# A change to a kernel

A Trainium2 kernel in Tile. Each change is traced through the code before it is run; then its result is given, and at the end why.

## The kernel

This version passes the check below. Lines that stand in the diff are not repeated here, as marked.

~~~python
import math
from contextlib import ExitStack
import concourse.bass as bass
import concourse.tile as tile
from concourse import mybir
from concourse.masks import make_identity
from concourse._compat import with_exitstack
F32 = mybir.dt.float32
AF = mybir.ActivationFunctionType
ALU = mybir.AluOpType
AX = mybir.AxisListType
P = 128
EPS = 1e-5
# ... lines 14 to 23 stand in the diff
    tc: tile.TileContext,
    x: bass.AP,
    norm_w: bass.AP,
    wa_t: bass.AP,
    wv_t: bass.AP,
    wo_t: bass.AP,
    rw_t: bass.AP,
    r_bias: bass.AP,
    gu_t: bass.AP,
    gu_bias: bass.AP,
    dn_t: bass.AP,
    dn_bias: bass.AP,
    c_in: bass.AP,
    w_mod: bass.AP,
    out: bass.AP,
):
    nc = tc.nc
# ... lines 41 to 87 stand in the diff
    nc.scalar.dma_start(rb_sb, r_bias.to_broadcast([P, E]))
    gub_sb = const.tile([P, E, 2 * IC], F32, name="gub_sb")
    nc.scalar.dma_start(gub_sb, gu_bias.rearrange("p (e j) -> p e j", e=E))
    dnb_sb = const.tile([E, D], F32, name="dnb_sb")
    nc.scalar.dma_start(dnb_sb, dn_bias)
    gu_sb = const.tile([P, E, 2 * I], F32, name="gu_sb")
    nc.scalar.dma_start(gu_sb, gu_t.rearrange("p (e j) -> p e j", e=E))
    dn_sb = const.tile([P, E * IC, D], F32, name="dn_sb")
# ... lines 96 to 428 stand in the diff
    from concourse.bass_utils import run_bass_kernel_spmd
    a = {n: np.asarray(v) for n, v in inputs.items()}
    E, I2, D = a["L0_ffn_gate_up_proj"].shape
# ... lines 432 to 438 stand in the diff
        "r_bias": a["L0_ffn_router_bias"].reshape(1, E),
        "gu_t": a["L0_ffn_gate_up_proj"].transpose(2, 0, 1).reshape(D, E * I2),
        "gu_bias": a["L0_ffn_gate_up_proj_bias"].reshape(E * I2 // 128, 128).T,
        "dn_t": a["L0_ffn_down_proj"].transpose(0, 2, 1),
        "dn_bias": a["L0_ffn_down_proj_bias"],
        "c": a["L0_c"],
        "w_mod": a["L0_wmod"],
    }
    nc = bacc.Bacc("TRN2", target_bir_lowering=False, num_devices=1)
    arrays, args = {}, []
    for name, v in laid.items():
        v = np.ascontiguousarray(v)
        arrays[f"in_{name}_dram"] = v
        args.append(
            nc.dram_tensor(f"in_{name}_dram", v.shape, mybir.dt.from_np(v.dtype), kind="ExternalInput").ap()
        )
    args.append(
        nc.dram_tensor("out_0_dram", laid["x"].shape, F32, kind="ExternalOutput").ap()
    )
    with tile.TileContext(nc) as tc:
        adaln_block_kernel(tc, *args)
    r = run_bass_kernel_spmd(nc, [arrays], core_ids=[0])
    return r.results[0]["out_0_dram"]
~~~

## The check

Each version is built for the chip and then run in the instruction-level simulator with its race detector on. The run must end, and the outputs must be finite and agree with the reference within bounds. A version can fail by a data race, a semaphore race, a deadlock, NaN or inf, wrong values, a read of memory that it has not written, or a refusal by the build. The simulator fills memory that was never written with NaN and refuses most reads of bytes that still belong to an earlier tile. Tile gives a tile its slot at its first write; tiles of one tag take their slots in the order in which the code first writes them, while other ready work may be reordered; a deadlock over slots is found when the kernel is built.

## Change 1, to the kernel above

~~~diff
--- before.py
+++ after.py
@@ -14,10 +14,7 @@
 ALPHA = 1.702
 LIMIT = 7.0
 TOP_K = 4
-SIG_MAX = 1.0 / (1.0 + math.exp(-ALPHA * LIMIT))
-def chain(*gens):
-    for g in gens:
-        yield from g
+SILU_MAX = ALPHA * LIMIT / (1.0 + math.exp(-ALPHA * LIMIT))
 @with_exitstack
 def adaln_block_kernel(
     ctx: ExitStack,
@@ -41,47 +38,55 @@
     B, T, D = x.shape
     H, M = 8, 16
     J = M + 1
-    NG = H * M
-    TT = P // B
-    NT = T // TT
-    KT = 4
-    NS = NT // KT
     E = rw_t.shape[1]
     I = dn_t.shape[1]
     IC = I // P
-    NW = KT * P
-    CHUNKS = [(0, 27), (27, 27), (54, 26), (80, 26), (106, 22)]
+    TQ = P // B
+    NCH = T // (2 * TQ)
+    CW = 2 * P
+    NP = NCH * TQ
+    NS = NCH // 2
+    NW = 2 * CW
+    GP = 2
+    GW = GP * B
+    NG = TQ // GP
     const = ctx.enter_context(tc.tile_pool(name="const", bufs=1))
-    sc_p = ctx.enter_context(tc.tile_pool(name="sc", bufs=2))
-    tile_p = ctx.enter_context(tc.tile_pool(name="tok", bufs=2))
-    scan_p = ctx.enter_context(tc.tile_pool(name="scan", bufs=3))
-    ffn_p = ctx.enter_context(tc.tile_pool(name="ffn", bufs=3))
+    xs_p = ctx.enter_context(tc.tile_pool(name="xs", bufs=9))
+    tok = ctx.enter_context(tc.tile_pool(name="tok", bufs=2))
+    lg_p = ctx.enter_context(tc.tile_pool(name="lg", bufs=3))
+    et_p = ctx.enter_context(tc.tile_pool(name="et", bufs=2))
+    scan_p = ctx.enter_context(tc.tile_pool(name="scan", bufs=2))
+    ffn_p = ctx.enter_context(tc.tile_pool(name="ffn", bufs=2))
     small = ctx.enter_context(tc.tile_pool(name="small", bufs=2))
+    dram = ctx.enter_context(tc.tile_pool(name="dram", bufs=2, space=bass.MemoryType.DRAM))
     PS = bass.MemoryType.PSUM
-    ps_gate = ctx.enter_context(tc.tile_pool(name="ps_gate", bufs=2, space=PS))
-    ps_gu = ctx.enter_context(tc.tile_pool(name="ps_gu", bufs=3, space=PS))
+    ps_s = ctx.enter_context(tc.tile_pool(name="ps_s", bufs=2, space=PS))
+    ps_mm = ctx.enter_context(tc.tile_pool(name="ps_mm", bufs=2, space=PS))
+    ps_gt = ctx.enter_context(tc.tile_pool(name="ps_gt", bufs=2, space=PS))
     ps_dn = ctx.enter_context(tc.tile_pool(name="ps_dn", bufs=1, space=PS))
-    ps_misc = ctx.enter_context(tc.tile_pool(name="ps_misc", bufs=2, space=PS))
+    ps_misc = ctx.enter_context(tc.tile_pool(name="ps_misc", bufs=1, space=PS))
     def misc_psum(name):
         return ps_misc.tile([P, 512], F32, tag="misc", name=name)
     c_sb = const.tile([B, D], F32, name="c_sb")
     nc.sync.dma_start(c_sb, c_in)
-    wmod_sb = const.tile([P, 6 * D], F32, name="wmod_sb")
+    wmod_sb = ffn_p.tile([P, 6 * D], F32, tag="wB", name="wmod_sb", bufs=1)
     nc.scalar.dma_start(wmod_sb, w_mod)
-    x_sb = const.tile([P, NT, D], F32, name="x_sb")
+    xs = {}
     def load_x(c):
-        nc.sync.dma_start(x_sb[:, c, :], x[:, c * TT : (c + 1) * TT, :])
-    for c in range(KT):
-        load_x(c)
-    wav = const.tile([P, NG * J + D], F32, name="wav")
-    nc.scalar.dma_start(wav[:, : NG * J], wa_t)
-    nc.scalar.dma_start(wav[:, NG * J :], wv_t)
+        xs[c] = xs_p.tile([P, 2, D], F32, tag="x", name=f"x{c}")
+        src = x.rearrange("b (c q k) d -> c k q b d", q=TQ, k=2)
+        for k in range(2):
+            nc.sync.dma_start(xs[c][:, k, :], src[c, k])
+    load_x(0)
+    load_x(1)
     nw_sb = const.tile([P, 1], F32, name="nw_sb")
     nc.sync.dma_start(nw_sb, norm_w)
+    wav = const.tile([P, (J + 1) * P], F32, name="wav")
+    nc.scalar.dma_start(wav[:, : J * P], wa_t)
+    nc.scalar.dma_start(wav[:, J * P :], wv_t)
+    load_x(2)
     wo_sb = const.tile([P, D], F32, name="wo_sb")
     nc.sync.dma_start(wo_sb, wo_t)
-    for c in range(KT, NT):
-        load_x(c)
     rw_sb = const.tile([P, E], F32, name="rw_sb")
     nc.scalar.dma_start(rw_sb, rw_t)
     rb_sb = const.tile([P, E], F32, name="rb_sb")
@@ -96,333 +101,470 @@
     nc.scalar.dma_start(dn_sb, dn_t.rearrange("e (ic p) d -> p (e ic) d", p=P))
     ident = const.tile([P, P], F32, name="ident")
     make_identity(nc, ident)
-    eps_sb = const.tile([P, 1], F32, name="eps_sb")
-    nc.gpsimd.memset(eps_sb, EPS)
-    state0 = const.tile([H * B, M], F32, name="state0")
+    same = const.tile([P, P], F32, name="same")
+    nc.gpsimd.memset(same, 1.0)
+    same3 = same.rearrange("p (h k) -> p h k", k=M)
+    nc.gpsimd.affine_select(
+        out=same3, in_=same3, compare_op=ALU.is_ge, fill=0.0, base=0,
+        pattern=[[-M, H], [0, M]], channel_multiplier=1,
+    )
+    nc.gpsimd.affine_select(
+        out=same3, in_=same3, compare_op=ALU.is_ge, fill=0.0, base=M - 1,
+        pattern=[[M, H], [0, M]], channel_multiplier=-1,
+    )
+    head = const.tile([H, P], F32, name="head")
+    nc.gpsimd.memset(head, 1.0)
+    head3 = head.rearrange("p (h k) -> p h k", k=M)
+    nc.gpsimd.affine_select(
+        out=head3, in_=head3, compare_op=ALU.is_equal, fill=0.0, base=0,
+        pattern=[[-1, H], [0, M]], channel_multiplier=1,
+    )
+    state0 = const.tile([P, B], F32, name="state0")
     nc.gpsimd.memset(state0, 0.0)
+    mhalf = const.tile([P, 2], F32, name="mhalf")
+    nc.gpsimd.memset(mhalf, -0.5)
     lower = const.tile([P, E, E], F32, name="lower")
     nc.gpsimd.memset(lower, 1.0)
     nc.gpsimd.affine_select(
         out=lower, in_=lower, compare_op=ALU.is_gt, fill=0.0, base=0,
         pattern=[[1, E], [-1, E]], channel_multiplier=0,
     )
+    mod = const.tile([P, 6, D], F32, name="mod")
+    def modulation():
+        sil = small.tile([B, D], F32, tag="sil", name="sil", bufs=1)
+        nc.scalar.activation(sil, c_sb, AF.Silu)
+        psil = misc_psum("psil")
+        nc.tensor.transpose(psil[:, :B], sil, ident[:B, :B])
+        silT = tok.tile([P, TQ, B], F32, tag="hn", name="silT")
+        nc.vector.tensor_copy(silT, psil[:, :B].unsqueeze(1).to_broadcast([P, TQ, B]))
+        for half in range(2):
+            pmod = misc_psum(f"pmod{half}")
+            nc.tensor.matmul(
+                pmod[:, : 3 * D],
+                silT.rearrange("p t b -> p (t b)"),
+                wmod_sb[:, half * 3 * D : (half + 1) * 3 * D],
+                start=True, stop=True,
+            )
+            m3 = mod[:, 3 * half : 3 * half + 3, :]
+            nc.scalar.copy(m3.rearrange("p a d -> p (a d)"), pmod[:, : 3 * D])
+            nc.vector.tensor_scalar(m3[:, 1, :], m3[:, 1, :], 1.0, None, ALU.add)
+            sgn = tok.tile([P, D], F32, tag="sgn", name=f"sgn{half}", bufs=1)
+            nc.vector.tensor_scalar(sgn, m3[:, 2, :], 0.0, 2.0, ALU.is_ge, ALU.mult)
+            mag = tok.tile([P, D], F32, tag="mag", name=f"mag{half}", bufs=1)
+            nc.vector.scalar_tensor_tensor(mag, m3[:, 2, :], -1.0, m3[:, 2, :], ALU.mult, ALU.max)
+            nc.vector.tensor_scalar(mag, mag, 0.25, None, ALU.max)
+            nc.vector.scalar_tensor_tensor(m3[:, 2, :], sgn, -1.0, mag, ALU.add, ALU.mult)
     ub1_sb = const.tile([P, E, IC], F32, name="ub1_sb")
-    nc.vector.tensor_scalar(ub1_sb, gub_sb[:, :, IC:], 1.0, None, ALU.add)
-    sig_c = const.tile([B, D], F32, name="sig_c")
-    nc.scalar.activation(sig_c, c_sb, AF.Sigmoid)
-    sil = const.tile([B, D], F32, name="sil")
-    nc.vector.tensor_tensor(sil, c_sb, sig_c, ALU.mult)
-    psil = misc_psum("psil")
-    nc.tensor.transpose(psil[:, :B], sil, ident[:B, :B])
-    silT = const.tile([P, B, TT], F32, name="silT")
-    nc.vector.tensor_copy(silT, psil[:, :B].unsqueeze(2).to_broadcast([P, B, TT]))
-    mod = const.tile([P, 6, D], F32, name="mod")
-    for half in range(2):
-        pmod = misc_psum(f"pmod{half}")
-        nc.tensor.matmul(
-            pmod[:, : 3 * D],
-            silT.rearrange("p b t -> p (b t)"),
-            wmod_sb[:, half * 3 * D : (half + 1) * 3 * D],
-            start=True, stop=True,
-        )
-        m3 = mod[:, 3 * half : 3 * half + 3, :]
-        nc.scalar.copy(m3.rearrange("p a d -> p (a d)"), pmod[:, : 3 * D])
-        nc.vector.tensor_scalar(m3[:, 1, :], m3[:, 1, :], 1.0, None, ALU.add)
-        sgn = const.tile([P, D], F32, name=f"sgn{half}")
-        nc.vector.tensor_scalar(sgn, m3[:, 2, :], 0.0, 2.0, ALU.is_ge, ALU.mult)
-        mag = const.tile([P, D], F32, name=f"mag{half}")
-        nc.vector.scalar_tensor_tensor(mag, m3[:, 2, :], -1.0, m3[:, 2, :], ALU.mult, ALU.max)
-        nc.vector.tensor_scalar(mag, mag, 0.25, None, ALU.max)
-        nc.vector.scalar_tensor_tensor(m3[:, 2, :], sgn, -1.0, mag, ALU.add, ALU.mult)
+    gb_sb = const.tile([P, E, IC], F32, name="gb_sb")
+    def biases():
+        nc.vector.tensor_scalar(ub1_sb, gub_sb[:, :, IC:], 1.0, None, ALU.add)
+        nc.vector.tensor_scalar(gb_sb, gub_sb[:, :, :IC], ALPHA, None, ALU.mult)
     def mod_row(i):
-        return mod[:, i, :].unsqueeze(1).to_broadcast([P, KT, D])
-    def layernorm(dst, src, scale_i, shift_i, tag):
-        mv = small.tile([P, KT, 2], F32, tag="mv" + tag, name="mv" + tag)
-        for k in range(KT):
+        return mod[:, i, :].unsqueeze(1).to_broadcast([P, 2, D])
+    todo = {}
+    def at(slot, fn, *args, o=5):
+        todo.setdefault((slot, o), []).append((fn, args))
+    def ln_stats(d, src, tag):
+        d["mv"] = small.tile([P, 2, 2], F32, tag="mv" + tag, name="mv" + tag)
+        for k in range(2):
             st = small.tile([P, 6], F32, tag="st" + tag, name="st" + tag)
             nc.vector.bn_stats(st, src[:, k, :])
-            nc.vector.bn_aggr(mv[:, k, :], st)
-        yield
-        rstd = small.tile([P, KT], F32, tag="rstd" + tag, name="rstd" + tag)
-        nc.scalar.activation(rstd, mv[:, :, 1], AF.Sqrt, bias=eps_sb)
-        yield
-        nc.vector.reciprocal(rstd, rstd)
-        for k in range(KT):
-            nc.vector.tensor_scalar(
-                dst[:, k, :], src[:, k, :], mv[:, k, 0:1], rstd[:, k : k + 1],
-                ALU.subtract, ALU.mult,
+            nc.vector.bn_aggr(d["mv"][:, k, :], st)
+        rs = small.tile([P, 2], F32, tag="rs" + tag, name="rs" + tag)
+        nc.gpsimd.tensor_scalar(rs, d["mv"][:, :, 1], EPS, None, ALU.add)
+        nc.gpsimd.tensor_tensor(rs, rs, mhalf, ALU.pow)
+        d["rs"] = rs
+    def ln_apply(d, dst, src, tag):
+        nm = small.tile([P, 2], F32, tag="nm" + tag, name="nm" + tag)
+        nc.vector.scalar_tensor_tensor(
+            nm, d["mv"][:, :, 0], -1.0, d["rs"], ALU.mult, ALU.mult
+        )
+        for k in range(2):
+            nc.scalar.activation(
+                dst[:, k, :], src[:, k, :], AF.Identity,
+                bias=nm[:, k : k + 1], scale=d["rs"][:, k : k + 1],
             )
-        nc.vector.tensor_tensor(dst, dst, mod_row(scale_i), ALU.mult)
-        nc.vector.tensor_tensor(dst, dst, mod_row(shift_i), ALU.add)
-    h_tiles = {}
-    g_tiles = {}
-    y_tiles = {}
-    r_tiles = {}
-    f_tiles = {}
-    def ln1(s):
-        h = sc_p.tile([P, KT, D], F32, tag="h", name=f"h{s}", bufs=3)
-        yield from layernorm(h, x_sb[:, s * KT : (s + 1) * KT, :], 1, 0, "a")
-        yield
-        ms = small.tile([P, KT], F32, tag="ms", name=f"ms{s}")
-        for k in range(KT):
-            sq = tile_p.tile([P, D], F32, tag="sq", name=f"sq{s}_{k}")
-            nc.scalar.activation(sq, h[:, k, :], AF.Square, accum_out=ms[:, k : k + 1])
-        rr = small.tile([P, KT], F32, tag="rr", name=f"rr{s}", bufs=3)
-        nc.scalar.activation(rr, ms, AF.Sqrt, bias=eps_sb, scale=1.0 / D)
-        yield
-        nc.vector.reciprocal(rr, rr)
-        h_tiles[s] = (h, rr)
-        yield
-    def gates(c):
-        h, rr = h_tiles[c // KT]
-        k = c % KT
-        hn = tile_p.tile([P, D], F32, tag="hn", name=f"hn{c}")
-        nc.scalar.activation(hn, h[:, k, :], AF.Copy, scale=rr[:, k : k + 1])
+    def ln_mod(dst, scale_i, shift_i):
+        nc.gpsimd.tensor_tensor(dst, dst, mod_row(scale_i), ALU.mult)
+        nc.gpsimd.tensor_tensor(dst, dst, mod_row(shift_i), ALU.add)
+    G = {}
+    def g_ln(c):
+        G[c] = g = {}
+        ln_stats(g, xs[c], "a")
+    def g_h(c):
+        g = G[c]
+        g["h"] = tok.tile([P, 2, D], F32, tag="h", name=f"h{c}")
+        ln_apply(g, g["h"], xs[c], "a")
+    def g_mod(c):
+        ln_mod(G[c]["h"], 1, 0)
+    def g_sq(c):
+        g = G[c]
+        ms = small.tile([P, 2], F32, tag="ms", name=f"ms{c}")
+        for k in range(2):
+            sq = tok.tile([P, D], F32, tag="sq", name=f"sq{c}_{k}", bufs=1)
+            nc.scalar.activation(sq, g["h"][:, k, :], AF.Square, accum_out=ms[:, k : k + 1])
+        rr = small.tile([P, 2], F32, tag="rr", name=f"rr{c}")
+        nc.gpsimd.tensor_scalar(rr, ms, 1.0 / D, EPS, ALU.mult, ALU.add)
+        nc.gpsimd.tensor_tensor(rr, rr, mhalf, ALU.pow)
+        g["rr"] = rr
+    def g_hn(c):
+        g = G[c]
+        g["hn"] = tok.tile([P, 2, D], F32, tag="hn", name=f"hn{c}")
+        for k in range(2):
+            nc.scalar.activation(
+                g["hn"][:, k, :], g["h"][:, k, :], AF.Copy, scale=g["rr"][:, k : k + 1]
+            )
+    def g_tr(c):
+        g = G[c]
         ph = misc_psum(f"ph{c}")
-        nc.tensor.transpose(ph[:, :P], hn, ident)
-        hnT = tile_p.tile([P, P], F32, tag="hnT", name=f"hnT{c}")
-        nc.scalar.activation(hnT, ph[:, :P], AF.Copy, scale=nw_sb)
-        ee = tile_p.tile([P, NG, J], F32, tag="ee", name=f"ee{c}")
-        mx = tile_p.tile([P, NG], F32, tag="mx", name=f"mx{c}")
-        v = tile_p.tile([P, NG], F32, tag="v", name=f"v{c}")
-        yield
-        for g0, n in CHUNKS:
-            last = g0 + n == NG
-            w = n * J + (D if last else 0)
-            pg = ps_gate.tile([P, 512], F32, tag="pg", name=f"pg{c}_{g0}")
+        for k in range(2):
+            nc.tensor.transpose(ph[:, k * P : (k + 1) * P], g["hn"][:, k, :], ident)
+        g["hnT"] = tok.tile([P, CW], F32, tag="hnT", name=f"hnT{c}")
+        nc.scalar.activation(g["hnT"], ph[:, :CW], AF.Copy, scale=nw_sb)
+    def g_xg(c):
+        g = G[c]
+        nc.gpsimd.tensor_tensor(g["h"], g["h"], mod_row(2), ALU.mult)
+        nc.gpsimd.tensor_tensor(xs[c], xs[c], g["h"], ALU.add)
+    def g_mm(c, b):
+        g = G[c]
+        if b == 0:
+            g["L"] = lg_p.tile([P, J + 1, CW], F32, tag="L", name=f"L{c}")
+        pg = ps_mm.tile([P, 2, CW], F32, tag="mm", name=f"pg{c}_{b}")
+        for jj in range(2):
+            j = 2 * b + jj
             nc.tensor.matmul(
-                pg[:, :w], hnT, wav[:, g0 * J : g0 * J + w], start=True, stop=True
+                pg[:, jj, :], wav[:, j * P : (j + 1) * P], g["hnT"], start=True, stop=True
             )
-            pg3 = pg[:, : n * J].rearrange("p (g j) -> p g j", j=J)
-            nc.scalar.copy(ee[:, g0 : g0 + n, :], pg3)
-            if last:
-                nc.scalar.copy(v, pg[:, n * J : w])
-            yield
-        nc.vector.tensor_reduce(mx, ee, AX.X, ALU.max)
-        yield
+        nc.scalar.copy(g["L"][:, 2 * b : 2 * b + 2, :], pg)
+    def half(p, i=None, n=1):
+        w = P // n
+        return slice(p * P + (i or 0) * w, p * P + ((i or 0) + 1) * w if i is not None else (p + 1) * P)
+    def g_max(c, p, i):
+        g = G[c]
+        if p == 0 and i == 0:
+            g["mx"] = tok.tile([P, CW], F32, tag="mx", name=f"mx{c}")
+        cols = half(p, i, 2)
+        nc.vector.tensor_reduce(
+            g["mx"][:, cols], g["L"][:, :J, cols].rearrange("p j t -> p t j"), AX.X, ALU.max
+        )
+    JP = [(0, 9), (9, J)]
+    def g_sub(c, p, i):
+        g = G[c]
+        j0, j1 = JP[i]
+        e = g["L"][:, j0:j1, half(p)]
         nc.gpsimd.tensor_tensor(
-            ee, ee, mx.unsqueeze(2).to_broadcast([P, NG, J]), ALU.subtract
-        )
-        yield
-        nc.scalar.activation(ee, ee, AF.Exp)
-        yield
-        z = tile_p.tile([P, NG], F32, tag="z", name=f"z{c}")
-        nc.vector.tensor_reduce(z, ee, AX.X, ALU.add)
+            e, e, g["mx"][:, half(p)].unsqueeze(1).to_broadcast([P, j1 - j0, P]), ALU.subtract
+        )
+    def g_exp(c, p):
+        e = G[c]["L"][:, :J, half(p)]
+        nc.scalar.activation(e, e, AF.Exp)
+    def g_sum(c, p, i):
+        g = G[c]
+        if p == 0 and i == 0:
+            g["z"] = tok.tile([P, CW], F32, tag="z", name=f"z{c}")
+        cols = half(p, i, 2)
+        nc.vector.tensor_reduce(
+            g["z"][:, cols], g["L"][:, :J, cols].rearrange("p j t -> p t j"), AX.X, ALU.add
+        )
+    def g_rec(c, p):
+        z = G[c]["z"][:, half(p)]
         nc.vector.reciprocal(z, z)
-        yield
-        g = scan_p.tile([H * B, TT, M, J], F32, tag="g", name=f"g{c}")
+    def g_norm(c, p, i):
+        g = G[c]
+        j0, j1 = JP[i]
+        e = g["L"][:, j0:j1, half(p)]
         nc.gpsimd.tensor_tensor(
-            ee, ee, z.unsqueeze(2).to_broadcast([P, NG, J]), ALU.mult
-        )
-        nc.gpsimd.tensor_tensor(ee[:, :, 0], ee[:, :, 0], v, ALU.mult)
-        for hh in range(H):
-            nc.sync.dma_start(
-                g[hh * B : (hh + 1) * B].rearrange("b t i j -> b t (i j)"),
-                ee[:, hh * M : (hh + 1) * M, :].rearrange("p i j -> p (i j)"),
+            e, e, g["z"][:, half(p)].unsqueeze(1).to_broadcast([P, j1 - j0, P]), ALU.mult
+        )
+        if i == 0:
+            u = g["L"][:, 0, half(p)]
+            nc.gpsimd.tensor_tensor(u, u, g["L"][:, J, half(p)], ALU.mult)
+    def g_et(c, i0, n):
+        g = G[c]
+        if i0 == 0:
+            g["U"] = et_p.tile([H, M, P], F32, tag="U", name=f"U{c}")
+            nc.sync.dma_start(g["U"], g["L"][:, 0, half(0)])
+            g["ET"] = et_p.tile([P, M, P], F32, tag="ET", name=f"ET{c}")
+        for i in range(i0, i0 + n):
+            nc.sync.dma_start(g["ET"][:, i, :], g["L"][i :: M, 1:J, half(0)])
+    S = {}
+    SV = {}
+    state = {"s": state0}
+    PR = {}
+    def s_u(gr):
+        c, r = divmod(gr, NG)
+        S[gr] = ps_s.tile([P, (M + 1) * GW], F32, tag="S", name=f"S{gr}")
+        nc.tensor.matmul(
+            S[gr][:, : M * GW].rearrange("p (i w) -> p i w", w=GW),
+            head, G[c]["U"][:, :, r * GW : (r + 1) * GW], start=True, stop=False,
+            skip_group_check=True,
+        )
+    def s_even(n):
+        c, q = divmod(n, TQ)
+        pr = scan_p.tile([P, M, B], F32, tag="pr", name=f"pr{n}", bufs=3)
+        nc.vector.tensor_tensor(
+            pr, G[c]["ET"][:, :, q * B : (q + 1) * B],
+            state["s"].unsqueeze(1).to_broadcast([P, M, B]), ALU.mult,
+        )
+        sl = n % GP
+        nc.tensor.matmul(
+            S[n // GP][:, : M * GW].rearrange("p (i w) -> p i w", w=GW)[:, :, sl * B : (sl + 1) * B],
+            same, pr, start=False, stop=True, skip_group_check=True,
+        )
+    def s_odd(n):
+        c, q = divmod(n, TQ)
+        sl = n % GP
+        bank = S[n // GP]
+        sm = bank[:, : M * GW].rearrange("p (i w) -> p i w", w=GW)[:, :, sl * B : (sl + 1) * B]
+        ed = G[c]["L"][:, :J, P + q * B : P + (q + 1) * B]
+        nc.vector.tensor_tensor(ed[:, 1:, :], ed[:, 1:, :], sm, ALU.mult)
+        s2 = bank[:, M * GW + sl * B : M * GW + (sl + 1) * B]
+        nc.vector.tensor_reduce(s2, ed.rearrange("p j b -> p b j"), AX.X, ALU.add)
+        state["s"] = s2
+    HG = NG // 2
+    def s_out(gr):
+        hc, r = divmod(gr, HG)
+        if r == 0:
+            SV[hc] = scan_p.tile([P, M + 1, HG * GW], F32, tag="SV", name=f"SV{hc}")
+        nc.scalar.copy(
+            SV[hc][:, :, r * GW : (r + 1) * GW],
+            S.pop(gr).rearrange("p (i w) -> p i w", w=GW),
+        )
+    A = {}
+    def a_y(c, hf):
+        if hf == 0:
+            A[c] = {
+                "yP": scan_p.tile([P, P], F32, tag="yP", name=f"yP{c}"),
+                "yD": scan_p.tile([P, P], F32, tag="yD", name=f"yD{c}"),
+            }
+        sv = SV.pop(2 * c + hf)
+        cols = slice(hf * P // 2, (hf + 1) * P // 2)
+        nc.sync.dma_start(A[c]["yP"][:, cols], sv[::M, :M, :])
+        nc.gpsimd.tensor_copy(A[c]["yD"][:, cols], sv[:, M, :])
+    def a_mm(c):
+        a = A[c]
+        a["po"] = misc_psum(f"po{c}")
+        for k, y in enumerate((a["yP"], a["yD"])):
+            nc.tensor.matmul(
+                a["po"][:, k * P : (k + 1) * P], y, wo_sb,
+                start=True, stop=True,
             )
-        g_tiles[c] = g
-        yield
-    def scan(c):
-        g = g_tiles.pop(c)
-        ys = scan_p.tile([H * B, TT, M], F32, tag="ys", name=f"ys{c}")
-        prev = state0 if c == 0 else y_tiles[c - 1][:, TT - 1, :]
-        for t in range(TT):
-            a = g[:, t, :, 1:]
-            nc.vector.tensor_tensor(
-                a, a, prev.unsqueeze(1).to_broadcast([H * B, M, M]), ALU.mult
-            )
-            nc.vector.tensor_reduce(ys[:, t, :], g[:, t, :, :], AX.X, ALU.add)
-            prev = ys[:, t, :]
-            yield
-        y_tiles[c] = ys
-    def attn_out(c):
-        s, k = c // KT, c % KT
-        ys = y_tiles[c]
-        yt = tile_p.tile([P, D], F32, tag="yt", name=f"yt{c}")
-        for hh in range(H):
-            nc.sync.dma_start(yt[:, hh * M : (hh + 1) * M], ys[hh * B : (hh + 1) * B])
-        yield
-        yield
-        py = misc_psum(f"py{c}")
-        nc.tensor.transpose(py[:, :P], yt, ident)
-        ytT = tile_p.tile([P, P], F32, tag="ytT", name=f"ytT{c}")
-        nc.scalar.copy(ytT, py[:, :P])
-        po = misc_psum(f"po{c}")
-        nc.tensor.matmul(po[:, :D], ytT, wo_sb, start=True, stop=True)
-        if k == 0:
-            r_tiles[s] = sc_p.tile([P, KT, D], F32, tag="r", name=f"r{s}")
-        yield
-        nc.vector.tensor_tensor(r_tiles[s][:, k, :], po[:, :D], h_tiles[s][0][:, k, :], ALU.add)
-        yield
-    def attn_post(s):
-        r = r_tiles.pop(s)
-        x1 = sc_p.tile([P, KT, D], F32, tag="x1", name=f"x1_{s}")
-        nc.vector.tensor_tensor(r, r, mod_row(2), ALU.mult)
-        nc.vector.tensor_tensor(x1, r, x_sb[:, s * KT : (s + 1) * KT, :], ALU.add)
-        h2 = sc_p.tile([P, KT, D], F32, tag="h2", name=f"h2_{s}")
-        yield from layernorm(h2, x1, 4, 3, "b")
-        ph = misc_psum(f"ph2_{s}")
-        for k in range(KT):
-            nc.tensor.transpose(ph[:, k * P : (k + 1) * P], h2[:, k, :], ident)
-        h2T = sc_p.tile([P, NW], F32, tag="h2T", name=f"h2T_{s}")
-        nc.scalar.copy(h2T, ph)
-        yield
+    def a_x1(c):
+        a = A[c]
+        t = tok.tile([P, 2, D], F32, tag="t", name=f"t{c}", bufs=1)
+        nc.vector.tensor_tensor(
+            t, a["po"][:, :CW].rearrange("p (k d) -> p k d", d=D), mod_row(2), ALU.mult
+        )
+        nc.gpsimd.tensor_tensor(xs[c], xs[c], t, ALU.add)
+    def a_ln(c):
+        ln_stats(A[c], xs[c], "b")
+    def a_h(c):
+        A[c]["h"] = tok.tile([P, 2, D], F32, tag="h2", name=f"h2_{c}", bufs=1)
+        ln_apply(A[c], A[c]["h"], xs[c], "b")
+    def a_mod(c):
+        ln_mod(A[c]["h"], 4, 3)
+    F = {}
+    def a_tr(c):
+        s, r = divmod(c, 2)
+        ph = misc_psum(f"ph2_{c}")
+        for k in range(2):
+            nc.tensor.transpose(ph[:, k * P : (k + 1) * P], A[c]["h"][:, k, :], ident)
+        if r == 0:
+            F[s] = {"h2T": ffn_p.tile([P, NW], F32, tag="h2T", name=f"h2T{s}")}
+        nc.scalar.copy(F[s]["h2T"][:, r * CW : (r + 1) * CW], ph[:, :CW])
+    KT = NW // P
+    def r_lg(s):
+        f = F[s]
         pr = misc_psum(f"pr{s}")
         for k in range(KT):
             nc.tensor.matmul(
-                pr[:, k * E : (k + 1) * E], h2T[:, k * P : (k + 1) * P], rw_sb,
+                pr[:, k * E : (k + 1) * E], f["h2T"][:, k * P : (k + 1) * P], rw_sb,
                 start=True, stop=True,
             )
-        lg = small.tile([P, KT, E], F32, tag="lg", name=f"lg{s}")
+        f["lg"] = lg = small.tile([P, KT, E], F32, tag="lg", name=f"lg{s}")
         nc.vector.tensor_tensor(
             lg, pr[:, : KT * E].rearrange("p (k e) -> p k e", e=E),
             rb_sb.unsqueeze(1).to_broadcast([P, KT, E]), ALU.add,
         )
         lmx = small.tile([P, KT], F32, tag="lmx", name=f"lmx{s}")
         nc.vector.tensor_reduce(lmx, lg, AX.X, ALU.max)
-        le = small.tile([P, KT, E], F32, tag="le", name=f"le{s}")
+        f["le"] = le = small.tile([P, KT, E], F32, tag="le", name=f"le{s}")
         nc.vector.tensor_tensor(
             le, lg, lmx.unsqueeze(2).to_broadcast([P, KT, E]), ALU.subtract
         )
+    def r_exp(s):
+        le = F[s]["le"]
         nc.scalar.activation(le, le, AF.Exp)
-        yield
-        other = lg.unsqueeze(2).to_broadcast([P, KT, E, E])
-        mine = lg.unsqueeze(3).to_broadcast([P, KT, E, E])
-        gt = small.tile([P, KT, E, E], F32, tag="gt", name=f"gt{s}")
+    def r_rank(s):
+        f = F[s]
+        other = f["lg"].unsqueeze(2).to_broadcast([P, KT, E, E])
+        mine = f["lg"].unsqueeze(3).to_broadcast([P, KT, E, E])
+        gt = small.tile([P, KT, E, E], F32, tag="gt", name=f"gt{s}", bufs=1)
         nc.vector.tensor_tensor(gt, other, mine, ALU.is_gt)
-        eq = small.tile([P, KT, E, E], F32, tag="eq", name=f"eq{s}")
+        eq = small.tile([P, KT, E, E], F32, tag="eq", name=f"eq{s}", bufs=1)
         nc.vector.tensor_tensor(eq, other, mine, ALU.is_equal)
         eqf = eq.rearrange("p k e f -> p k (e f)")
-        nc.vector.tensor_tensor(
+        nc.gpsimd.tensor_tensor(
             eqf, eqf,
             lower.rearrange("p e f -> p (e f)").unsqueeze(1).to_broadcast([P, KT, E * E]),
             ALU.mult,
         )
-        nc.vector.tensor_tensor(gt, gt, eq, ALU.add)
+        nc.gpsimd.tensor_tensor(gt, gt, eq, ALU.add)
+        f["gt"] = gt
+    def r_comb(s):
+        f = F[s]
         rank = small.tile([P, KT, E], F32, tag="rank", name=f"rank{s}")
-        nc.vector.tensor_reduce(rank, gt, AX.X, ALU.add)
-        yield
+        nc.vector.tensor_reduce(rank, f["gt"], AX.X, ALU.add)
         comb = small.tile([P, KT, E], F32, tag="comb", name=f"comb{s}")
-        nc.vector.scalar_tensor_tensor(comb, rank, float(TOP_K), le, ALU.is_lt, ALU.mult)
+        nc.vector.scalar_tensor_tensor(comb, rank, float(TOP_K), f["le"], ALU.is_lt, ALU.mult)
         cs = small.tile([P, KT], F32, tag="cs", name=f"cs{s}")
         nc.vector.tensor_reduce(cs, comb, AX.X, ALU.add)
         nc.vector.reciprocal(cs, cs)
         nc.vector.tensor_tensor(
             comb, comb, cs.unsqueeze(2).to_broadcast([P, KT, E]), ALU.mult
         )
-        yield
+        f["comb"] = comb
+    def r_bc(s):
+        f = F[s]
         pc = misc_psum(f"pc{s}")
         for k in range(KT):
-            nc.tensor.transpose(pc[:E, k * P : (k + 1) * P], comb[:, k, :], ident)
-        cT = small.tile([E, NW], F32, tag="cT", name=f"cT{s}")
-        nc.scalar.copy(cT, pc[:E, :])
-        pb = misc_psum(f"pb{s}")
-        for k in range(KT):
+            nc.tensor.transpose(pc[:E, k * P : (k + 1) * P], f["comb"][:, k, :], ident)
+        f["cT"] = small.tile([E, NW], F32, tag="cT", name=f"cT{s}")
+        nc.scalar.copy(f["cT"], pc[:E, :])
+        cA = ffn_p.tile([P, NW], F32, tag="w", name=f"cA{s}")
+        nc.scalar.mul(cA[:E, :], pc[:E, :], 1.0 / ALPHA)
+        f["cD"] = dram.tile([E, NW], F32, tag="cD", name=f"cD{s}")
+        nc.sync.dma_start(f["cD"], cA[:E, :])
+    def r_wb(s, e0, n):
+        f = F[s]
+        if e0 == 0:
+            f["wB"] = ffn_p.tile([P, E, NW], F32, tag="wB", name=f"wB{s}", bufs=1)
+        src = f["cD"][e0 : e0 + n].rearrange("e n -> (e n)").unsqueeze(0)
+        nc.sync.dma_start(f["wB"][:, e0 : e0 + n, :], src.to_broadcast([P, n * NW]))
+    def e_front(s, u):
+        e, ic = divmod(u, IC)
+        f = F[s]
+        pup = ps_mm.tile([P, NW], F32, tag="mm", name=f"pup{s}_{u}")
+        nc.tensor.matmul(
+            pup, gu_sb[:, e, I + ic * P : I + (ic + 1) * P], f["h2T"], start=True, stop=True
+        )
+        up = ffn_p.tile([P, NW], F32, tag="up", name=f"up{s}_{u}", bufs=5)
+        nc.scalar.activation(up, pup, AF.Identity, bias=ub1_sb[:, e, ic : ic + 1])
+        nc.gpsimd.tensor_scalar(up, up, 1.0 + LIMIT, 1.0 - LIMIT, ALU.min, ALU.max)
+        f["up", u] = up
+    def e_gate(s, u):
+        e, ic = divmod(u, IC)
+        f = F[s]
+        pgt = ps_gt.tile([P, NW], F32, tag="gt", name=f"pgt{s}_{u}")
+        nc.tensor.matmul(
+            pgt, gu_sb[:, e, ic * P : (ic + 1) * P], f["h2T"], start=True, stop=True
+        )
+        nc.scalar.activation(pgt, pgt, AF.Silu, bias=gb_sb[:, e, ic : ic + 1], scale=ALPHA)
+        f["gt", u] = pgt
+    def e_act(s, u):
+        f = F[s]
+        up = f["up", u]
+        nc.vector.scalar_tensor_tensor(up, f.pop(("gt", u)), SILU_MAX, up, ALU.min, ALU.mult)
+    def e_down(s, e):
+        f = F[s]
+        pd = ps_dn.tile([P, NW], F32, tag="pd", name=f"pd{s}_{e}")
+        for ic in range(IC):
             nc.tensor.matmul(
-                pb[:, k * D : (k + 1) * D], cT[:, k * P : (k + 1) * P], dnb_sb,
-                start=True, stop=True,
+                pd, dn_sb[:, e * IC + ic, :], f.pop(("up", e * IC + ic)),
+                start=(ic == 0), stop=(ic == IC - 1),
             )
-        y = sc_p.tile([P, KT, D], F32, tag="y", name=f"y{s}")
-        nc.scalar.copy(y.rearrange("p k d -> p (k d)"), pb)
-        f_tiles[s] = (x1, h2T, comb, y)
-        yield
-    def experts(s, es):
-        x1, h2T, comb, y = f_tiles[s]
-        acts = {}
-        def front(e, ic):
-            pgt = ps_gu.tile([P, NW], F32, tag="gu", name=f"pgt{s}_{e}_{ic}")
-            nc.tensor.matmul(pgt, gu_sb[:, e, ic * P : (ic + 1) * P], h2T, start=True, stop=True)
-            pup = ps_gu.tile([P, NW], F32, tag="gu", name=f"pup{s}_{e}_{ic}")
-            nc.tensor.matmul(
-                pup, gu_sb[:, e, I + ic * P : I + (ic + 1) * P], h2T, start=True, stop=True
-            )
-            gt = ffn_p.tile([P, NW], F32, tag="gate", name=f"gate{s}_{e}_{ic}")
-            nc.scalar.activation(gt, pgt, AF.Identity, bias=gub_sb[:, e, ic : ic + 1])
-            up = ffn_p.tile([P, NW], F32, tag="up", name=f"up{s}_{e}_{ic}")
-            nc.scalar.activation(up, pup, AF.Identity, bias=ub1_sb[:, e, ic : ic + 1])
-            sg = ffn_p.tile([P, NW], F32, tag="sg", name=f"sg{s}_{e}_{ic}")
-            nc.scalar.activation(sg, gt, AF.Sigmoid, scale=ALPHA)
-            return gt, up, sg
-        def back(e, ic, gt, up, sg):
-            if ic == 0:
-                acts[e] = ffn_p.tile([P, IC, NW], F32, tag="act", name=f"act{s}_{e}", bufs=2)
-            nc.vector.tensor_scalar(up, up, 1.0 - LIMIT, 1.0 + LIMIT, ALU.max, ALU.min)
-            nc.vector.scalar_tensor_tensor(up, gt, LIMIT, up, ALU.min, ALU.mult)
-            nc.vector.scalar_tensor_tensor(acts[e][:, ic, :], sg, SIG_MAX, up, ALU.min, ALU.mult)
-        def down(e):
-            act = acts.pop(e)
-            pd = ps_dn.tile([P, KT, D], F32, tag="pd", name=f"pd{s}_{e}")
-            for k in range(KT):
-                for ic in range(IC):
-                    nc.tensor.matmul(
-                        pd[:, k, :], act[:, ic, k * P : (k + 1) * P], dn_sb[:, e * IC + ic, :],
-                        start=(ic == 0), stop=(ic == IC - 1),
-                    )
-            return pd
-        def combine(e, pd):
-            for k in range(KT):
-                nc.vector.scalar_tensor_tensor(
-                    y[:, k, :], pd[:, k, :], comb[:, k, e : e + 1], y[:, k, :], ALU.mult, ALU.add
-                )
-        waiting, downs = None, None
-        for e in es:
-            for ic in range(IC):
-                made = (e, ic, *front(e, ic))
-                yield
-                if downs is not None:
-                    combine(*downs)
-                    downs = None
-                if waiting is not None:
-                    back(*waiting)
-                    if waiting[1] == IC - 1:
-                        downs = (waiting[0], down(waiting[0]))
-                waiting = made
-                yield
-        back(*waiting)
-        if downs is not None:
-            combine(*downs)
-        downs = (waiting[0], down(waiting[0]))
-        yield
-        combine(*downs)
-        yield
-    def finish(s):
-        x1, _, _, y = f_tiles.pop(s)
-        nc.vector.tensor_tensor(y, y, mod_row(5), ALU.mult)
-        nc.vector.tensor_tensor(y, y, x1, ALU.add)
-        for k in range(KT):
-            c = s * KT + k
-            nc.sync.dma_start(out[:, c * TT : (c + 1) * TT, :], y[:, k, :])
-        yield
-    def run(gen):
-        for _ in gen:
-            pass
-    run(ln1(0))
-    run(gates(0))
-    run(gates(1))
-    for c in range(NT):
-        s, k = c // KT, c % KT
-        beside = []
-        if c > 0:
-            beside.append(attn_out(c - 1))
-        if k == 1 and s + 1 < NS:
-            beside.append(ln1(s + 1))
-        if c + 2 < NT:
-            beside.append(gates(c + 2))
-        if s > 0:
-            if k == 0:
-                beside.append(attn_post(s - 1))
-            beside.append(experts(s - 1, range(k * E // KT, (k + 1) * E // KT)))
-            if k == KT - 1:
-                beside.append(finish(s - 1))
-        other = chain(*beside)
-        for _ in scan(c):
-            next(other, None)
-            next(other, None)
-        run(other)
-    run(attn_out(NT - 1))
-    run(attn_post(NS - 1))
-    run(experts(NS - 1, range(E)))
-    run(finish(NS - 1))
+        f["pd", e] = pd
+    def e_comb(s, e):
+        f = F[s]
+        pd = f.pop(("pd", e))
+        if e == 0:
+            f["yT"] = ffn_p.tile([P, NW], F32, tag="yT", name=f"yT{s}")
+            nc.vector.tensor_tensor(f["yT"], pd, f["wB"][:, e, :], ALU.mult)
+            return
+        w = ffn_p.tile([P, NW], F32, tag="w", name=f"w{s}_{e}")
+        nc.vector.tensor_tensor(w, pd, f["wB"][:, e, :], ALU.mult)
+        nc.gpsimd.tensor_tensor(f["yT"], f["yT"], w, ALU.add)
+    def e_out(s, r):
+        f = F[s]
+        c = 2 * s + r
+        pb = misc_psum(f"pb{c}")
+        for k in range(2):
+            blk = slice((2 * r + k) * P, (2 * r + k + 1) * P)
+            o = pb[:, k * P : (k + 1) * P]
+            nc.tensor.matmul(o, f["yT"][:, blk], ident, start=True, stop=False)
+            nc.tensor.matmul(o, f["cT"][:, blk], dnb_sb, start=False, stop=True)
+        t = tok.tile([P, 2, D], F32, tag="y", name=f"y{c}", bufs=1)
+        nc.vector.tensor_tensor(
+            t, pb[:, :CW].rearrange("p (k d) -> p k d", d=D), mod_row(5), ALU.mult
+        )
+        nc.gpsimd.tensor_tensor(t, t, xs[c], ALU.add)
+        dst = out.rearrange("b (c q k) d -> c k q b d", q=TQ, k=2)
+        for k in range(2):
+            nc.sync.dma_start(dst[c, k], t[:, k, :])
+    for n in range(-1, NP):
+        if n >= 0:
+            at(n, s_odd, n, o=0)
+        if n + 1 < NP:
+            at(n, s_even, n + 1, o=1)
+    for gr in range(NP // GP):
+        at(gr * GP - 2, s_u, gr, o=0 if gr == 0 else 2)
+        at(gr * GP + GP, s_out, gr, o=2)
+    at(-60, modulation)
+    at(-30, biases)
+    for c in range(NCH):
+        s0 = c * TQ
+        if c >= 3:
+            at(s0 - 48, load_x, c)
+        at(s0 - 44, g_ln, c)
+        at(s0 - 43, g_h, c)
+        at(s0 - 42, g_mod, c)
+        at(s0 - 41, g_sq, c)
+        at(s0 - 40, g_hn, c)
+        at(s0 - 39, g_tr, c)
+        at(s0 - 38, g_xg, c)
+        for b in range((J + 1) // 2):
+            at(s0 - 32 + b * 12 // 9, g_mm, c, b)
+        for p in range(2):
+            for i in range(2):
+                at(s0 - 20 + 2 * p + i, g_max, c, p, i)
+                at(s0 - 19 + 2 * p + i, g_sub, c, p, i)
+                at(s0 - 14 + 3 * p + i, g_sum, c, p, i)
+                at(s0 - 11 + 3 * p + i, g_norm, c, p, i)
+            at(s0 - 15, g_exp, c, p)
+            at(s0 - 12 + 3 * p, g_rec, c, p)
+        for r in range(4):
+            at(s0 - 9 + r, g_et, c, 4 * r, 4)
+        e0 = s0 + TQ
+        at(s0 + TQ // 2 + 1, a_y, c, 0, o=3)
+        at(e0 + 1, a_y, c, 1, o=3)
+        at(e0 + 3, a_mm, c)
+        at(e0 + 3, a_x1, c)
+        at(e0 + 4, a_ln, c)
+        at(e0 + 5, a_h, c)
+        at(e0 + 5, a_mod, c)
+        at(e0 + 6, a_tr, c)
+    for s in range(NS):
+        e0 = (2 * s + 2) * TQ
+        at(e0 + 7, r_lg, s)
+        at(e0 + 8, r_exp, s)
+        at(e0 + 8, r_rank, s)
+        at(e0 + 9, r_comb, s)
+        at(e0 + 10, r_bc, s)
+        for k in range(4):
+            at(e0 + 11 + k, r_wb, s, 2 * k, 2)
+        for u in range(E * IC):
+            at(e0 + 7 + 2 * u, e_front, s, u)
+            at(e0 + 8 + 2 * u, e_gate, s, u)
+            at(e0 + 9 + 2 * u, e_act, s, u)
+        for e in range(E):
+            at(e0 + 12 + 4 * e, e_down, s, e)
+            at(e0 + 14 + 4 * e, e_comb, s, e)
+        at(e0 + 44, e_out, s, 0)
+        at(e0 + 45, e_out, s, 1)
+    with tc.manual_schedule():
+        for key in sorted(todo):
+            for fn, args in todo[key]:
+                fn(*args)
 def kernel(**inputs):
     import numpy as np
     import concourse.bacc as bacc
@@ -432,7 +574,7 @@
     laid = {
         "x": a["L0_attn_x"],
         "norm_w": a["L0_attn_norm_w"].reshape(D, 1),
-        "wa_t": a["L0_attn_W_a"].T,
+        "wa_t": a["L0_attn_W_a"].reshape(D, 17, D).transpose(2, 1, 0).reshape(D, 17 * D),
         "wv_t": a["L0_attn_W_v"].T,
         "wo_t": a["L0_attn_W_out"].T,
         "rw_t": a["L0_ffn_router_weight"].T,
~~~

### Trace

1. Hunks in the diff's order.
   - Constants: `SIG_MAX` and `chain` go; `SILU_MAX` arrives.
   - Sizes and pools: `TQ`, `NCH`, `CW`, `GP`, `GW` and `NG` are new. Pools `xs`, `lg`, `et` and `dram` are added. PSUM pools are `ps_s` 2, `ps_mm` 2, `ps_gt` 2, `ps_dn` 1, `ps_misc` 1.
   - Loads: `xs[c]` are rotating tiles holding token pairs. `wav` is now j-major, and `wmod_sb` takes tag `wB`.
   - Body: generators become slot functions queued by `at(...)` and run in sorted order under `tc.manual_schedule()`. The scan takes two tokens per trip, using matmuls with `same` and `head`.
   - Host: `wa_t` is transposed to [d, j, g].

2. Sizes. The constants fit B=8, E=8, I=256: the old `H * B` rows, four `r_wb` calls of two experts, and `e_down` at 12+4e feeding `e_out` at 44. Then TQ=16, CW=256, NW=512, GW=16, NG=8. An S tile is 17*16*4 = 1088 B, inside a bank. Pools total 2+2+2+1+1 = 8 banks, which fits.

3. Does SBUF fit? In bytes per partition, small tiles rounded to 32:
   - const 40608, xs 9*1024 = 9216, lg 3*18432 = 55296, et 4*8192 = 32768;
   - scan 1536+8704+2048 = 12288;
   - ffn 16384+10240+3*4096 = 38912;
   - tok 14848, small 8448.
   The sum is 212384. The Trainium skill's SBUF page gives about 208 KiB usable, 212992. It fits by a few hundred bytes with these shapes.

4. Host layout. `reshape(D, 17, D).transpose(2, 1, 0)` turns rows (g, j) into columns j*128+g. `g_mm` uses `wav[:, j * P : (j + 1) * P]` as lhsT, so `L[g, j, t]` holds logit j of group g, and j=17 holds v. This agrees with the old (g, j) meaning.

5. Scan algebra. `ET[h*16+j, i, t]` comes from `L[i :: M, 1:J]`, stepping partitions in dim 0 only. `pr` multiplies by state j. `same` sums within a head and replicates to all 16 partitions. `head` with `U` adds the input term. `s_odd` multiplies `ed[:, 1:, :]` by the replicated even state and reduces into `s2` on partition (h, i), the layout `s_even` reads next. Each Vector instruction here has one PSUM tensor input, and writes to PSUM are fp32.

6. Written bits. `s_u` has `start=True` over columns 0..255 of the bank. `s_even` adds with `start=False` to columns whose bits are set. The Vector write of `s2` at columns 256..271 leaves bits alone by the PSUM page. The next `start=True` on that slot follows `s_out(gr-2)`: both fall at (2gr-2, o=2), and `s_out(gr-2)` was appended two loop trips earlier. The S rotation closes.

7. Other slots. `ps_misc` has one buffer, and each user evacuates before the next; `a_mm` and `a_x1` are adjacent in one list. `wB`: last `e_comb` at e0+42, next first write at e0+43. `L` with 3 buffers: chunk c is last read at s0+15, and c+3 is first written at s0+16. `xs`: `e_out` of an even chunk is at s0+76, while c+9 loads at s0+96. `up` with 5: at most four live. No cycle appears in trace order.

8. Softmax schedule, c=0, s0=0. Does every maximum precede its subtraction? The calls are
   `at(s0 - 20 + 2 * p + i, g_max, c, p, i)` and `at(s0 - 19 + 2 * p + i, g_sub, c, p, i)`.
   By hand:
   - p=0, i=0: `g_max` into slot -20, `g_sub` appended to slot -19.
   - p=0, i=1: `g_max` appended to slot -19, `g_sub` into slot -18.
   Both use the default o=5, so list (-19, 5) holds `g_sub(0,0,0)` before `g_max(0,0,1)`. `sorted(todo)` orders keys only; within a key, append order is kept.

9. What does each touch? The index `i` means different things. In `g_max`, `half(p, i, 2)` is a half of the tokens: i=0 writes `mx` columns 0..63, i=1 writes 64..127. In `g_sub`, `j0, j1 = JP[i]` is a part of j, while the tokens are `half(p)`, columns 0..127. So `g_sub(0,0,0)` reads `g["mx"][:, half(p)]`, columns 0..127, when only 0..63 have been written.

10. Could anything else have written columns 64..127? `g["mx"]` is a fresh tile of tag `mx` in `tok`, first written by `g_max(0,0,0)`. Tag `mx` has no earlier tile; chunk 0's is the first on its slot, since chunk 1's softmax lies 16 slots later. Nothing else writes `mx`. Those bytes are unwritten when the GpSimd subtract reads them.

11. Could dependency tracking put the later maximum first? No. In trace order the subtract reads before `g_max(0,0,1)` writes, so the recorded edge makes the maximum wait for the subtract. `g_max(0,0,1)` would also then reduce over `L` whose j 0..8 have already been altered. The p=1 half repeats this in slot -17: `g_sub(0,1,0)` reads columns 128..255 before `g_max(0,1,1)` writes 192..255.

12. Do the sums share it? `g_sum` p=0 is at -14 and -13, `g_rec` at -12, `g_norm` at -11 and -10. For p=1: -11, -10, then -9, then -8 and -7. `g_exp` at -15 follows the last `g_sub` at -16. These are ordered; only the max/sub pair overlaps.

13. Remaining places. `SILU_MAX` with `scale=ALPHA` and `cA` scaled by 1/ALPHA reproduces the clamped gate: silu is increasing above the limit, and stays below `SILU_MAX` under it. `g_xg` turns x into x + gate*h after `g_sq` and `g_hn` have read h; `a_x1` adds gate*po, equal to the old sum. On GpSimd `ALU.pow` with two tensors the Trainium skill does not say; nothing printed refuses it. GpSimd operands are all in SBUF.

14. Weighing. The SBUF sum is tight but fits, and the unproven `pow` is only a possibility. The read of `mx` columns 64..127 before any write is certain on every schedule, in chunk 0, ahead of the scan. Those bytes are NaN fill in the simulator. The cause met first is the unwritten read, so the forecast is a failure as a read of never-written memory.

Verdict before the run: it reads memory that it has not written, or goes out of bounds (chance of passing: 5 in 100).

### Result

The version read memory that it had not written, or went out of bounds.

~~~text
RuntimeError: Attempt to read data for sbuf tensor mx0_287 (id: 60) accessed memory that's partially uninitialized
~~~

## Trying a fix

Step 9, resting on the append order of step 8, already found this fault. `mx0_287` is chunk 0's `mx` tile, and "partially uninitialized" is columns 64..127, missing when `g_sub(0,0,0)` reads 0..127. A repair must put both `g_max` token halves before either `g_sub` part.

~~~diff
--- before.py
+++ after.py
@@ -527,5 +527,5 @@
         for p in range(2):
             for i in range(2):
-                at(s0 - 20 + 2 * p + i, g_max, c, p, i)
+                at(s0 - 20 + 2 * p + i, g_max, c, p, i, o=4)
                 at(s0 - 19 + 2 * p + i, g_sub, c, p, i)
                 at(s0 - 14 + 3 * p + i, g_sum, c, p, i)
~~~

In slots -19 and -17 of chunk 0 the second maximum now sorts at o=4, ahead of the subtract at o=5, for every chunk and both halves. `L` is complete by slot -22, so the earlier position is safe. No tile, byte or slot count changes. The sums, scan and slot rotations recount cleanly. What remains is a fault in the scan or experts, or wrong values, hidden by the early stop. Chance of passing: 86 in 100.

The patched version passed the check.

The run confirms the order: both maxima of a token half now precede its subtracts, so the fault is cured; the patched version was not run on a chip. `o=4` also moves `g_max` ahead of the other o=5 work in its slots, including slots -20 and -18, where no subtract of the same half needed it. Every slot number and the rest of the change stay. The printed sum, reciprocal and normalise slots need no mending.

## Why change 1 failed

The rule comes from the code: `sorted(todo)` orders keys (slot, o), and calls under one key keep append order. Before the change, one `nc.vector.tensor_reduce(mx, ee, AX.X, ALU.max)` filled all of `mx` before the single subtract.

By the code a chip would be harmed (not run): in those columns j 0..8 would lose stale values and j 9..16 the later maximum, so one softmax would mix two shifts.

The trace in hindsight. Steps 8 to 10 decided it: the shared key, the two meanings of `i`, and a fresh `mx`. The slots in steps 7, 8, 11 and 12 recount correctly, as do the 212384 bytes.

Step 5 is false in "Each Vector instruction here has one PSUM tensor input": the `tensor_reduce` in `s_odd` reads only `ed` in SBUF, and the first `s_even` reads `state0` in SBUF, so both have none; the count is at most one.

Step 1 is false in calling `NG` new: the old code has `NG = H * M`, and the change redefines the name as `TQ // GP`.

Steps 2 and 3 rest on shapes inferred because the inputs are not printed. The pass of the patched version settles, for build and simulator, the doubts over space and over `ALU.pow` on GpSimd; it settles nothing about a chip.

To carry over. When a change splits a producer and its consumer into slot-queued pieces sharing an index, write out the range each piece touches and the append order within a shared slot. Here the index split the tokens in one function and j in the other.
